# Pool engine: regrouping the semaphore waits around the expert-row scatters, the row-id update and the per-tile output scatters

A Trainium2 kernel in raw Bass, reviewed for correctness before it was run.

## The reference

~~~python
import numpy as np
import jax
import jax.numpy as jnp
def _softmax(x, axis=-1):
    return jax.nn.softmax(x, axis=axis)
def _gelu(x):
    return jax.nn.gelu(x, approximate=True)
def _silu(x):
    return jax.nn.silu(x)
def _sigmoid(x):
    return jax.nn.sigmoid(x)
def _layernorm(x, axis=-1, eps=1e-05):
    m = jnp.mean(x, axis=axis, keepdims=True)
    v = jnp.var(x, axis=axis, keepdims=True)
    return (x - m) / jnp.sqrt(v + eps)
def _scatter_add(tgt, idx, src, axis=0):
    return tgt.at[idx].add(src)
def _segment_sum(src, seg, n):
    return jax.ops.segment_sum(src, seg, n)
kernel_name = 'mk_pixart_resid_d1_seqx_r8_8ba66b'
def setup_inputs(seed: int=0):
    np.random.seed(seed)
    _w = jnp.asarray
    def _rec_inputs():
        import jax
        import jax.numpy as jnp
        _rk = jax.random.key(seed)
        x = -0.0002928 + 1 * jax.random.normal(jax.random.fold_in(_rk, 1), (128, 64, 128), jnp.float32)
        _lenS = 64 - jax.random.randint(jax.random.fold_in(_rk, 7), (128,), 0, max(1, 64 // 4) + 1, jnp.int32)
        _lenS2 = 64 - jax.random.randint(jax.random.fold_in(_rk, 8), (128,), 0, max(1, 64 // 4) + 1, jnp.int32)
        cond_1024 = 0.000887014 + 1.03683 * jax.random.normal(jax.random.fold_in(_rk, 11), (128, 128), jnp.float32)
        _ctx_1024P = jax.random.normal(jax.random.fold_in(_rk, 12), (128, 16, 128), jnp.float32)
        _ctx_1024c = jax.random.dirichlet(jax.random.fold_in(_rk, 512), 0.3 * jnp.ones((16,), jnp.float32), (128, 64))
        _ctx_1024t = jnp.einsum('bsk,bkd->bsd', _ctx_1024c, _ctx_1024P)
        _ctx_1024t = _ctx_1024t * jax.lax.rsqrt(jnp.mean(jnp.square(_ctx_1024t)) + 1e-12) * 0.953939
        ctx_1024 = -0.000761806 + 0.999296 * (_ctx_1024t + 0.3 * jax.random.normal(jax.random.fold_in(_rk, 612), (128, 64, 128), jnp.float32))
        return (x, cond_1024, ctx_1024)
    x, cond_1024, ctx_1024 = _rec_inputs()
    def _L0_xcond_setup():
        import jax, jax.numpy as jnp
        import numpy as np
        import math
        B, S, CTX, D, H, DH = (2, 256, 32, 128, 16, 64)
        INNER = H * DH
        DFF = 4 * D
        def layernorm(x, eps=1e-05):
            m = jnp.mean(x, axis=-1, keepdims=True)
            v = jnp.var(x, axis=-1, keepdims=True)
            return (x - m) * jax.lax.rsqrt(v + eps)
        def adaln(x, t, w, b):
            emb = t @ w + b
            scale, shift = jnp.split(emb, 2, axis=-1)
            return layernorm(x) * (1.0 + scale) + shift
        def mha(xq, ctx, wq, wk, wv, wo, bo):
            b, sq, _ = xq.shape
            sk = ctx.shape[1]
            q = (xq @ wq).reshape(b, sq, H, DH).transpose(0, 2, 1, 3)
            k = (ctx @ wk).reshape(b, sk, H, DH).transpose(0, 2, 1, 3)
            v = (ctx @ wv).reshape(b, sk, H, DH).transpose(0, 2, 1, 3)
            scores = jnp.einsum('bhqd,bhkd->bhqk', q, k) / math.sqrt(DH)
            attn = jax.nn.softmax(scores, axis=-1)
            out = jnp.einsum('bhqk,bhkd->bhqd', attn, v)
            out = out.transpose(0, 2, 1, 3).reshape(b, sq, INNER)
            return out @ wo + bo
        def glu_ff(x, w1, b1, w2, b2):
            u = x @ w1 + b1
            a, gate = jnp.split(u, 2, axis=-1)
            return a * jax.nn.gelu(gate, approximate=False) @ w2 + b2
        key = jax.random.key(seed)
        ks = jax.random.split(key, 24)
        s = 1.0 / math.sqrt(D)
        def n(k, shape, scale=1.0):
            return jax.random.normal(k, shape, dtype=jnp.float32) * scale
        return {'x': n(ks[0], (B, S, D)), 't': n(ks[1], (B, 1, D)), 'context': n(ks[2], (B, CTX, D)), 'attn1_wq': n(ks[3], (D, INNER), s), 'attn1_wk': n(ks[4], (D, INNER), s), 'attn1_wv': n(ks[5], (D, INNER), s), 'attn1_wo': n(ks[6], (INNER, D), s), 'attn1_bo': n(ks[7], (D,), 0.01), 'attn2_wq': n(ks[8], (D, INNER), s), 'attn2_wk': n(ks[9], (D, INNER), s), 'attn2_wv': n(ks[10], (D, INNER), s), 'attn2_wo': n(ks[11], (INNER, D), s), 'attn2_bo': n(ks[12], (D,), 0.01), 'ff_w1': n(ks[13], (D, 2 * DFF), s), 'ff_b1': n(ks[14], (2 * DFF,), 0.01), 'ff_w2': n(ks[15], (DFF, D), 1.0 / math.sqrt(DFF)), 'ff_b2': n(ks[16], (D,), 0.01), 'norm1_w': n(ks[17], (D, 2 * D), s), 'norm1_b': n(ks[18], (2 * D,), 0.01), 'norm2_w': n(ks[19], (D, 2 * D), s), 'norm2_b': n(ks[20], (2 * D,), 0.01), 'norm3_w': n(ks[21], (D, 2 * D), s), 'norm3_b': n(ks[22], (2 * D,), 0.01)}
    _L0_xcond_all = _L0_xcond_setup()
    _L0_xcond_in = {k: v for k, v in _L0_xcond_all.items() if k in ('attn1_wq', 'attn1_wk', 'attn1_wv', 'attn1_wo', 'attn1_bo', 'attn2_wq', 'attn2_wk', 'attn2_wv', 'attn2_wo', 'attn2_bo', 'ff_w1', 'ff_b1', 'ff_w2', 'ff_b2', 'norm1_w', 'norm1_b', 'norm2_w', 'norm2_b', 'norm3_w', 'norm3_b')}
    del _L0_xcond_all
    def _L0_ffn_setup():
        import jax, jax.numpy as jnp
        import numpy as np
        TOP_K = 2
        key = jax.random.key(seed)
        k1, k2, k3, k4 = jax.random.split(key, 4)
        B, S, H, F, E = (2, 256, 128, 352, 8)
        hidden_states = jax.random.normal(k1, (B, S, H), dtype=jnp.float32)
        wqkv = jax.random.normal(k2, (3 * E, H), dtype=jnp.float32) * 0.02
        w1 = jax.random.normal(k3, (E, 2 * F, H), dtype=jnp.float32) * 0.02
        w2 = jax.random.normal(k4, (E, H, F), dtype=jnp.float32) * 0.02
        return {'hidden_states': hidden_states, 'wqkv': wqkv, 'w1': w1, 'w2': w2}
    _L0_ffn_all = _L0_ffn_setup()
    _L0_ffn_in = {k: v for k, v in _L0_ffn_all.items() if k in ('wqkv', 'w1', 'w2')}
    del _L0_ffn_all
    return {'x': x, 'cond_1024': cond_1024, 'ctx_1024': ctx_1024, 'L0_xcond_attn1_wq': _L0_xcond_in['attn1_wq'], 'L0_xcond_attn1_wk': _L0_xcond_in['attn1_wk'], 'L0_xcond_attn1_wv': _L0_xcond_in['attn1_wv'], 'L0_xcond_attn1_wo': _L0_xcond_in['attn1_wo'], 'L0_xcond_attn1_bo': _L0_xcond_in['attn1_bo'], 'L0_xcond_attn2_wq': _L0_xcond_in['attn2_wq'], 'L0_xcond_attn2_wk': _L0_xcond_in['attn2_wk'], 'L0_xcond_attn2_wv': _L0_xcond_in['attn2_wv'], 'L0_xcond_attn2_wo': _L0_xcond_in['attn2_wo'], 'L0_xcond_attn2_bo': _L0_xcond_in['attn2_bo'], 'L0_xcond_ff_w1': _L0_xcond_in['ff_w1'], 'L0_xcond_ff_b1': _L0_xcond_in['ff_b1'], 'L0_xcond_ff_w2': _L0_xcond_in['ff_w2'], 'L0_xcond_ff_b2': _L0_xcond_in['ff_b2'], 'L0_xcond_norm1_w': _L0_xcond_in['norm1_w'], 'L0_xcond_norm1_b': _L0_xcond_in['norm1_b'], 'L0_xcond_norm2_w': _L0_xcond_in['norm2_w'], 'L0_xcond_norm2_b': _L0_xcond_in['norm2_b'], 'L0_xcond_norm3_w': _L0_xcond_in['norm3_w'], 'L0_xcond_norm3_b': _L0_xcond_in['norm3_b'], 'L0_ffn_wqkv': _L0_ffn_in['wqkv'], 'L0_ffn_w1': _L0_ffn_in['w1'], 'L0_ffn_w2': _L0_ffn_in['w2']}
def reference(x, cond_1024, ctx_1024, L0_xcond_attn1_wq, L0_xcond_attn1_wk, L0_xcond_attn1_wv, L0_xcond_attn1_wo, L0_xcond_attn1_bo, L0_xcond_attn2_wq, L0_xcond_attn2_wk, L0_xcond_attn2_wv, L0_xcond_attn2_wo, L0_xcond_attn2_bo, L0_xcond_ff_w1, L0_xcond_ff_b1, L0_xcond_ff_w2, L0_xcond_ff_b2, L0_xcond_norm1_w, L0_xcond_norm1_b, L0_xcond_norm2_w, L0_xcond_norm2_b, L0_xcond_norm3_w, L0_xcond_norm3_b, L0_ffn_wqkv, L0_ffn_w1, L0_ffn_w2):
    import jax
    import jax.numpy as jnp
    def _L0_xcond_ref(x, t, context, attn1_wq, attn1_wk, attn1_wv, attn1_wo, attn1_bo, attn2_wq, attn2_wk, attn2_wv, attn2_wo, attn2_bo, ff_w1, ff_b1, ff_w2, ff_b2, norm1_w, norm1_b, norm2_w, norm2_b, norm3_w, norm3_b):
        import jax, jax.numpy as jnp
        import numpy as np
        import math
        B, S, CTX, D, H, DH = (2, 256, 32, 128, 16, 64)
        INNER = H * DH
        DFF = 4 * D
        def layernorm(x, eps=1e-05):
            m = jnp.mean(x, axis=-1, keepdims=True)
            v = jnp.var(x, axis=-1, keepdims=True)
            return (x - m) * jax.lax.rsqrt(v + eps)
        def adaln(x, t, w, b):
            emb = t @ w + b
            scale, shift = jnp.split(emb, 2, axis=-1)
            return layernorm(x) * (1.0 + scale) + shift
        def mha(xq, ctx, wq, wk, wv, wo, bo):
            b, sq, _ = xq.shape
            sk = ctx.shape[1]
            q = (xq @ wq).reshape(b, sq, H, DH).transpose(0, 2, 1, 3)
            k = (ctx @ wk).reshape(b, sk, H, DH).transpose(0, 2, 1, 3)
            v = (ctx @ wv).reshape(b, sk, H, DH).transpose(0, 2, 1, 3)
            scores = jnp.einsum('bhqd,bhkd->bhqk', q, k) / math.sqrt(DH)
            attn = jax.nn.softmax(scores, axis=-1)
            out = jnp.einsum('bhqk,bhkd->bhqd', attn, v)
            out = out.transpose(0, 2, 1, 3).reshape(b, sq, INNER)
            return out @ wo + bo
        def glu_ff(x, w1, b1, w2, b2):
            u = x @ w1 + b1
            a, gate = jnp.split(u, 2, axis=-1)
            return a * jax.nn.gelu(gate, approximate=False) @ w2 + b2
        h1 = adaln(x, t, norm1_w, norm1_b)
        x = mha(h1, h1, attn1_wq, attn1_wk, attn1_wv, attn1_wo, attn1_bo) + x
        h2 = adaln(x, t, norm2_w, norm2_b)
        x = mha(h2, context, attn2_wq, attn2_wk, attn2_wv, attn2_wo, attn2_bo) + x
        h3 = adaln(x, t, norm3_w, norm3_b)
        x = glu_ff(h3, ff_w1, ff_b1, ff_w2, ff_b2) + x
        return x
    def _L0_ffn_ref(hidden_states, wqkv, w1, w2):
        import jax, jax.numpy as jnp
        import numpy as np
        TOP_K = 2
        b, s, h = hidden_states.shape
        E = w1.shape[0]
        mixed = hidden_states @ wqkv.T
        q, k, v = jnp.split(mixed, 3, axis=-1)
        q = q.astype(jnp.float32)
        k = k.astype(jnp.float32)
        v = v.astype(jnp.float32)
        attn = jax.nn.softmax(q[..., :, None] * k[..., None, :], axis=-1)
        logits = jnp.einsum('bsej,bsj->bse', attn, v).reshape(-1, E)
        top_logits, idx = jax.lax.top_k(logits, TOP_K)
        scores = jax.nn.softmax(top_logits.astype(jnp.float32), axis=-1).astype(hidden_states.dtype)
        N = b * s
        x = hidden_states.reshape(N, h)
        token_ids = jnp.repeat(jnp.arange(N), TOP_K)
        expert_ids = idx.reshape(-1)
        x_rep = x[token_ids]
        out = jnp.zeros_like(x_rep)
        for e in range(E):
            h1 = x_rep @ w1[e].T
            a, g = jnp.split(h1, 2, axis=-1)
            he = jax.nn.silu(a) * g @ w2[e].T
            out = out + jnp.where((expert_ids == e)[:, None], he, jnp.zeros((), out.dtype))
        out = out * scores.reshape(-1, 1)
        combined = out.reshape(N, TOP_K, h).sum(axis=1)
        return combined.reshape(b, s, h)
    x = x + _L0_xcond_ref(_layernorm(x, axis=-1), cond_1024[:, None, :], ctx_1024, L0_xcond_attn1_wq, L0_xcond_attn1_wk, L0_xcond_attn1_wv, L0_xcond_attn1_wo, L0_xcond_attn1_bo, L0_xcond_attn2_wq, L0_xcond_attn2_wk, L0_xcond_attn2_wv, L0_xcond_attn2_wo, L0_xcond_attn2_bo, L0_xcond_ff_w1, L0_xcond_ff_b1, L0_xcond_ff_w2, L0_xcond_ff_b2, L0_xcond_norm1_w, L0_xcond_norm1_b, L0_xcond_norm2_w, L0_xcond_norm2_b, L0_xcond_norm3_w, L0_xcond_norm3_b)
    x = x + _L0_ffn_ref(_layernorm(x, axis=-1), L0_ffn_wqkv, L0_ffn_w1, L0_ffn_w2)
    return x
_drawn_inputs = setup_inputs
def setup_inputs(seed=0):
    import zlib
    import numpy as np
    out = dict(_drawn_inputs(seed))
    spreads = {}
    factors = {'L0_xcond_attn1_bo': 8.0,
     'L0_xcond_attn2_bo': 8.0,
     'L0_xcond_ff_b1': 8.0,
     'L0_xcond_ff_b2': 8.0,
     'L0_xcond_norm1_b': 4.968,
     'L0_xcond_norm2_b': 8.0,
     'L0_xcond_norm3_b': 8.0,
     'L0_ffn_wqkv': 8.0,
     'L0_ffn_w1': 8.0,
     'L0_ffn_w2': 8.0}
    for name, (base, spread) in spreads.items():
        noise = np.random.default_rng([zlib.crc32(name.encode()), seed]).standard_normal(out[name].shape)
        drawn = base * np.exp(spread * noise) if base else spread * noise
        out[name] = jnp.asarray(drawn.astype(out[name].dtype))
    for name, factor in factors.items():
        out[name] = (out[name] * factor).astype(out[name].dtype)
    return out
~~~

## The kernel before

This version passed the check below.

Parts that the change does not touch are left out, as marked.

~~~python
from contextlib import ExitStack
from itertools import count
import concourse.bass as bass
from concourse import mybir
F32 = mybir.dt.float32
F32R = mybir.dt.float32r
U32 = mybir.dt.uint32
ALU = mybir.AluOpType
ACT = mybir.ActivationFunctionType
AX_X = mybir.AxisListType.X
P = 128
EPS = 1e-5
def pixart_block_moe(nc, t_in, out):
    x_d, cond_d, ctx_d = t_in["x"], t_in["cond_1024"], t_in["ctx_1024"]
    B, S, D = x_d.shape
    assert D == P and ctx_d.shape[1] == S == 64
    INNER = t_in["L0_xcond_attn1_wq"].shape[1]
    DH = 64
    H = INNER // DH
    HG = 8
    DFF = t_in["L0_xcond_ff_w2"].shape[0]
    FT = DFF // P
    E, F2, _ = t_in["L0_ffn_w1"].shape
    F = F2 // 2
    CT = 512
    NT = CT // P
    NC = B * S // CT
    SCALE = float(DH) ** -0.5
    UNITS = 2 * H // HG
# ... lines 30 to 34 left out
    emb_s = nc.dram_tensor("emb_s", [B, 6 * D], F32).ap()
    emb_v = emb_s.rearrange("(c t s) (n k) -> c n s t k", t=NT, s=2, n=3)
    x1_s = nc.dram_tensor("x1_s", [NC, P, NT, D], F32).ap()
    xn_s = nc.dram_tensor("xn_s", [NC, P, NT, D], F32).ap()
    y1_s = nc.dram_tensor("y1_s", [NC, P, NT, D], F32).ap()
    u_s = nc.dram_tensor("u_s", [NC, P, NT, D], F32).ap()
    GROUPS = ((0, 12), (12, NC))
    NG = len(GROUPS)
    RW = 132
    REG = [(b - a) * CT + P for a, b in GROUPS]
    OFF = [0, E * REG[0] + P]
    TB = 8
    BODIES = [-(-((b - a) * 2 * NT + E - 1) // TB) for a, b in GROUPS]
    START = [0, BODIES[0], BODIES[0] + BODIES[1]]
    TILES = TB * START[2]
    WS = 2 * F + 3 * P
    rows_s = nc.dram_tensor("rows_s", [OFF[1] + E * REG[1] + P, RW], F32).ap()
    y2_s = nc.dram_tensor("y2_s", [2 * B * S, D], F32).ap()
    y2_v = y2_s.rearrange("(k c p t) d -> k c p (t d)", k=2, c=NC, p=P)
    ctx = ExitStack()
    with ctx:
        def sem(name):
            return ctx.enter_context(nc.semaphore(name))
        def sb(name, shape, dt=F32, where=ctx):
            return where.enter_context(nc.sbuf_tensor(name, shape, dt))
# ... lines 60 to 93 left out
        with ExitStack() as phase_a:
# ... lines 95 to 100 left out
            WR = sa("WR", [P, 2, 3 * E], F32R)
# ... lines 102 to 146 left out
        with ExitStack() as phase_b:
            def sbb(name, shape, dt=F32):
                return sb(name, shape, dt, phase_b)
            WE = sbb("WE", [P, E, WS])
# ... lines 151 to 160 left out
            TMX = TB * BODIES[0]
# ... lines 162 to 165 left out
        psum = [ctx.enter_context(nc.psum_tensor(f"ps{i}", [P, CT], F32)) for i in range(8)]
# ... lines 167 to 169 left out
        RINGS = ([*psum[5:7], psT, psH, *psS], [*psum[5:7], psT, psH, *psS], [*psum[5:7], psT, psH], [*psum[5:7], psH])
# ... lines 171 to 223 left out
        block = ctx.enter_context(nc.Block())
        def mm3(ps, w, m, first=True, last=True, add=False):
            for n, (i, j) in enumerate([(1, 0), (0, 1), (0, 0)]):
                mm = nc.tensor.matmul(ps, w(i), m(j), start=(first and n == 0), stop=(last and n == 2))
            return mm
        def f32(ap):
            return ap.bitcast(F32)
        SR = [psum[i] for i in range(4)]
# ... lines 232 to 241 left out
        NSU = len(tiles)
        t_of = {t: n for n, t in enumerate(tiles)}
        RS = 21
        EXPERTS = {(NC + 1, 2): (0, 2), (NC + 1, 3): (2, 5), (NC + 2, 0): (5, E)}
        def ok(c):
            return not isinstance(c, int) or 0 <= c < NC
        def first(c):
            return isinstance(c, int) and c == 0
        def c_last(c):
# ... lines 251 to 272 left out
        EARLY = 2
# ... lines 274 to 277 left out
        STAGES = (((2, 1, "ln2", hx_hi[1]), (4, 1, "context", cx_lo), (6, 3, "backf", x1_done)),
# ... lines 279 to 306 left out
        def _(sp):
# ... lines 308 to 340 left out
            def ln_x(c):
                sp.wait_ge(nrm[0], c + 1)
                sp.dma_start(xn_s[c], x_in[:]).then_inc(st_xn, 16)
                sp.wait_ge(mods[0], 2 * c + 2)
                if not first(c):
                    load_mod(c - 1, 1)
            def load_experts():
# ... lines 348 to 352 left out
            def round_(i):
# ... lines 354 to 395 left out
                if ok(i):
                    if not first(i):
                        sp.wait_ge(cx, i)
                    sp.dma_start(c_in[:], ctx_v[i]).then_inc(ld_c, 16)
# ... lines 400 to 409 left out
            def load_tiles(d):
                row_regs = [sp.alloc_register(f"row{next(serial)}") for r in range(TB)]
                for k in range(TB // 4):
                    sp.reg_load(row_regs[4 * k:4 * k + 4], rowtab[0:1, 4 * k:4 * k + 4] if isinstance(d, int) and d == 0
                                else rowtab[0:1, bass.ds(TB * d + 4 * k, 4)])
                for r in range(TB):
                    if not first(d):
                        sp.wait_ge(y_cp, TB * d + r - TB + 1)
                        sp.wait_ge(tg_cp, TB * d + r - TB + 1)
                    at = sp.snap(row_regs[r], donate=True, min_val=0, max_val=rows_s.shape[0] - P)
                    sp.dma_start(xr[:, r, :], rows_s[bass.ds(at, P), :]).then_inc(xl[r], 16)
                for r in range(TB):
                    sp.free_register(row_regs[r])
            def load_cb(c, q, nth):
                if nth is not None:
                    sp.wait_ge(st_cb[q], 16 * nth)
                for k in range(2):
# ... lines 427 to 434 left out
            sp.wait_ge(tb_done, 1)
            sp.wait_ge(st_rows, 16 * 2 * NT * GROUPS[0][1])
            sp.wait_ge(st_pad, 16 * E)
            sp.wait_ge(st_dm, 16 * NG)
# ... lines 439 to 442 left out
            sp.wait_ge(tb_done, 2)
            sp.wait_ge(st_rows, 16 * 2 * NT * NC)
            sp.wait_ge(st_pad, 2 * 16 * E)
            assert GROUPS[0][1] == 3 * (BODIES[1] - 1)
            load_tiles(START[1])
            all_y(0)
            for q in range(3):
                load_cb(q, q, None)
            with sp.Fori(1, BODIES[1] - 1) as b:
                load_tiles(b + START[1])
# ... lines 453 to 460 left out
            for q in range(4):
                load_cb(GROUPS[1][0] + q, q, None if q == 3 else BODIES[1] - 1)
            for q in range(4):
                store_cb(GROUPS[1][0] + q, q, 1 if q == 3 else BODIES[1])
# ... lines 465 to 467 left out
        def _(pe):
# ... lines 469 to 500 left out
            def keys(i, u, h):
# ... lines 502 to 508 left out
                src = hk if a == 0 else cT
                mm3(key_bank(u, h)[:], lambda k: Mw[a][:, k, g * HG + h, :], lambda k: src[:, k, :]).then_inc(k_done, 1)
            def scores(i, u, p):
                n = 4 * seq(i, u) + p
# ... lines 513 to 518 left out
                HH = HG // 2
# ... lines 520 to 534 left out
            def weigh(i, u, p):
# ... lines 536 to 544 left out
                for s in range(2):
                    for par in range(2):
                        rows = slice(64 * par, 64 * par + 64)
                        mm = nc.tensor.matmul(pst[par][:].rearrange("p (h r k) -> p h r k", h=4, r=2)[:, :, s, :],
                                              tm[rows, (par + s) % 2, p, :],
                                              pt[rows, p % 2, :].rearrange("p (h r k) -> p h r k", h=4, r=2)[:, :, s, :],
                                              start=True, stop=True)
                        if s == 1:
# ... lines 553 to 570 left out
            def back(c, ready, done):
                pe.wait_ge(ready, c + 1)
                turn4(psM, done, lambda k: oT[:, k * P:(k + 1) * P])
            def ln_turn(c, k):
                pe.wait_ge(*((nrm[3], c + 1) if k == 3 else (mods[k], 2 * c + 2)))
                turn4(psM, hx[k], lambda t: rows[:, 0, t, 0:D] if k == 3 else (h1 if k == 0 else htm)[:, t, :])
            def glu_up(c, f):
                n = FT * c + f
                if not (isinstance(n, int) and n < 1):
                    pe.wait_ge(glu, n)
                for bank, col in ((psS[0], f * P), (psS[1], DFF + f * P)):
                    mm = mm3(bank[:], lambda k: W1[:, k, col:col + P], lambda k: h3[:, k, :])
                mm.then_inc(ff_done, 1)
            def glu_down(c, f):
                pe.wait_ge(glu_lo, FT * c + f + 1)
                mm3(psM[:], lambda k: W2[:, k, f, :], lambda k: gl[:, k, :], first=f == 0, last=f == FT - 1).then_inc(f2_done, 1)
            def router(c):
                for t in range(NT):
                    mm = mm3(psM[:, t * 3 * E:(t + 1) * 3 * E], lambda k: h3[:, k, t * P:(t + 1) * P], lambda k: WR[:, k, :])
                mm.then_inc(rm_done, 1)
            def place(c):
# ... lines 592 to 615 left out
            def slot(i, u):
# ... lines 617 to 647 left out
                if last:
                    weigh(li, lu, 3)
                def misc(lag, stage, evacuated=None):
                    if ok(i - lag):
                        if last and evacuated is None:
                            for w in t_free(li, lu, 3):
                                wait(w)
# ... lines 655 to 657 left out
                def turn_context(c):
                    pe.wait_ge(ld_c, 16 * (c + 1))
                    turn4(psM, cx, lambda k: c_in[:, k, :])
                glu_here = u == 3 and ok(i - 2)
                if glu_here and here:
                    pe.wait_ge(sub_done, 4 * seq(i, u) + 4)
                stages = STAGES[u]
                if u == 3 and not glu_here and ok(i):
                    pe.wait_ge(o_out[0], i + 1)
                    if last:
                        pe.wait_ge(pt_done, 4 * seq(li, lu) + 4)
                    turn4(psT, back1, lambda k: oT[:, k * P:(k + 1) * P])
                for h in range(HG):
                    if then:
                        next_key(h)
                    if glu_here and h == 2:
# ... lines 674 to 676 left out
                        if ok(i):
                            pe.wait_ge(o_out[0], i + 1)
                            if last:
                                pe.wait_ge(pt_done, 4 * seq(li, lu) + 4)
                            turn4(psT, back1, lambda k: oT[:, k * P:(k + 1) * P])
                    for k, (at, lag, name, _) in enumerate(stages):
                        if at == h:
                            misc(lag, {"ln1": lambda c: ln_turn(c, 0), "ln2": lambda c: ln_turn(c, 1),
                                       "ln3": lambda c: ln_turn(c, 2), "ln4": lambda c: ln_turn(c, 3),
                                       "context": turn_context, "router": router, "place": place,
                                       "back2": lambda c: back(c, o_out[1], back2),
                                       "backf": lambda c: back(c, f2_out, backf)}[name],
                                 None if not any(ok(i - l) for _, l, _, _ in stages[:k]) else sum(ok(i - l) for _, l, _, _ in stages[:k]))
                    if last and h >= 2:
                        project(li, lu, h - 2)
# ... lines 692 to 705 left out
            pe.wait_ge(mods[0], 2)
            turn4(psM, hx[0], lambda t: h1[:, t, :])
            for h in range(HG):
                keys(0, 0, h)
            rounds(pe, lambda i: [slot(i, u) for u in range(4)])
            WEf = WE[:].rearrange("p e f -> p (e f)")
            bA, bG, bX, bU, bY = (psum[0], psum[1]), (psum[3], psum[4]), psum[5], psum[6], (psum[7], psum[2])
# ... lines 713 to 715 left out
            def turn_x(n, r, nth):
                pe.wait_ge(xl[r], 16 * nth)
                if not first(n):
                    pe.wait_ge(xt_cp, n)
                nc.tensor.transpose(bX[:, 0:P], xr[:, r, 0:D], ident[:]).then_inc(xt_pe, 1)
            def up(n, r, v):
                pe.wait_ge(xt_cp, n + 1)
                if not (isinstance(n, int) and n < 2):
                    pe.wait_ge(sil_done, n - 1)
                    pe.wait_ge(u_done2, n - 1)
                nc.tensor.matmul(bA[r % 2][:, 0:F], xT[:, r % 2, :], WEf[:, bass.ds(v, F)], start=True, stop=True)
                nc.tensor.matmul(bG[r % 2][:, 0:F], xT[:, r % 2, :], WEf[:, bass.ds(v + F, F)], start=True, stop=True).then_inc(up_pe, 1)
            def turn_u(n, r):
                pe.wait_ge(u_done2, n + 1)
                if not first(n):
                    pe.wait_ge(ut_cp, n)
                for k in range(3):
                    mm = nc.tensor.transpose(bU[:, k * P:(k + 1) * P], ux[:, r % 2, k * P:(k + 1) * P], ident[:])
                mm.then_inc(ut_pe, 1)
            def down(n, r, v):
                pe.wait_ge(ut_cp, n + 1)
                if not (isinstance(n, int) and n < 2):
                    pe.wait_ge(y_cp, n - 1)
                for k in range(3):
                    mm = nc.tensor.matmul(bY[r % 2][:, 0:D], uT[:, r % 2, k * P:(k + 1) * P], WEf[:, bass.ds(v + 2 * F + k * P, P)],
                                          start=k == 0, stop=k == 2)
                mm.then_inc(y_pe, 1)
            def tiles_pe(d, last=False):
                regs = [pe.alloc_register(f"w{next(serial)}") for r in range(TB)]
                for k in range(TB // 4):
                    pe.reg_load(regs[4 * k:4 * k + 4], wtab[0:1, bass.ds(TB * d + 4 * k, 4)] if not isinstance(d, int)
                                else wtab[0:1, TB * d + 4 * k:TB * d + 4 * k + 4])
                vs = [expert(reg) for reg in regs]
                if not first(d):
                    earlier = [pe.snap(kept[k], min_val=0, max_val=(E - 1) * WS) for k in range(2)]
                for r in range(TB):
                    n = TB * d + r
                    up(n, r, vs[r])
                    if not (last and r == TB - 1):
                        turn_x(n + 1, (r + 1) % TB, d + 1 + (r + 1) // TB)
                    if not (first(d) and r < 1):
                        turn_u(n - 1, r - 1)
                    if not (first(d) and r < 2):
                        down(n - 2, r, vs[r - 2] if r >= 2 else earlier[r])
                if last:
                    turn_u(TILES - 1, TB - 1)
                    for r in (TB - 2, TB - 1):
                        down(TB * d + r, r, vs[r])
# ... lines 764 to 781 left out
        def _(act):
# ... lines 783 to 839 left out
            def ln_hi(c, k):
                act.wait_ge(hx[k], c + 1)
                if k == 2 and not first(c):
                    act.wait_ge(rm_done, c)
                if k < 2:
# ... lines 845 to 876 left out
            def rows_copy(c):
                act.wait_ge(nrm[3], c + 1)
                copy(rows[:, 1, :, 0:D], rows[:, 0, :, 0:D]).then_inc(rw_cp, 1)
            def gate_exp(c):
                act.wait_ge(rk, RS * c + 12)
# ... lines 882 to 891 left out
            def tm_split(c):
                act.wait_ge(mods[0], 2 * c + 2)
                if not first(c):
                    act.wait_ge(t_done, 8 * seq(c, 0))
                copy(h_tm[:, 0], h1[:]).then_inc(tm_done, 1)
# ... lines 897 to 899 left out
            def slot(i, u):
# ... lines 901 to 913 left out
                if last:
                    weigh_hi(li, lu, 3)
                hooks = {0: ((1, 0, tm_split), (3, 1, lambda c: ln_hi(c, 1)), (5, 1, context)),
                         1: ((5, 3, lambda c: ln_hi(c, 3)), (6, 3, rows_copy), (8, 3, mix_out)),
                         2: ((3, 2, lambda c: ln_hi(c, 2)), (5, 2, lambda c: glu_act(c, 0)), (6, 2, lambda c: glu_split(c, 0)),
                             (0, 3, router_exp), (8, -1, lambda c: ln_hi(c, 0))),
                         3: ((1, 3, gate_exp),)}[u]
                for h in range(HG + 1):
                    for at, lag, stage in hooks:
                        if at == h and ok(i - lag):
                            stage(i - lag)
# ... lines 925 to 938 left out
            for h in range(HG):
                keys_hi(0, 0, h)
            rounds(act, lambda i: [slot(i, u) for u in range(4)])
            bA, bX, bY = (psum[0], psum[1]), psum[5], (psum[7], psum[2])
            def copy_x(n, r):
# ... lines 944 to 952 left out
            def weigh_y(n, r, nth):
                act.wait_ge(y_pe, n + 1)
                if not first(nth):
                    act.wait_ge(st_yo[r], 16 * nth)
                nc.scalar.activation(yo[:, r, :], bY[r % 2][:, 0:D], ACT.Copy, scale=xr[:, r, D:D + 1]).then_inc(y_cp, 1)
            def tiles_act(d, last=False):
                for r in range(TB):
# ... lines 960 to 962 left out
                    silu(n, r)
                    if not (first(d) and r < 2):
                        weigh_y(n - 2, (r - 2) % TB, d if r >= 2 else d - 1)
            copy_x(0, 0)
# ... lines 967 to 970 left out
            tiles_act(START[2] - 1, last=True)
            weigh_y(TILES - 2, TB - 2, START[2] - 1)
            weigh_y(TILES - 1, TB - 1, START[2] - 1)
        @block.vector
        def _(dve):
# ... lines 976 to 979 left out
            for n, tile in enumerate(tiles):
# ... lines 981 to 996 left out
                else:
                    op = nc.vector.tensor_scalar(emb[:, tile[1], 0:D], ps[:, 0:D], 1.0, None, ALU.add)
                op.then_inc(su_dve, 1)
            dve.wait_ge(su_act, NSU + 1)
            tensor(W1[:, 1, :], raw1[:], f32(W1[:, 0, :]), ALU.subtract).then_inc(su_dve, 1)
            dve.wait_ge(su_act, NSU + 2)
            tensor(W2[:, 1], raw2[:], f32(W2[:, 0]), ALU.subtract).then_inc(su_dve, 1)
            def heads(ap):
                return ap.rearrange("p (h k) -> p h k", h=HG)
            def peak(i, u, p):
                n = 4 * seq(i, u) + p
# ... lines 1008 to 1017 left out
            def ln_stats(k, c, src):
# ... lines 1019 to 1026 left out
                dve.wait_ge(stat[k], z + 7)
                nc.vector.tensor_scalar(v[:, 4, :], v[:, 0, :], 0.5, None, ALU.mult).then_inc(stat[k], 1)
                nc.vector.scalar_tensor_tensor(v[:, 3, :], v[:, 1, :], D / 4.0, v[:, 1, :], ALU.mult, ALU.mult).then_inc(stat[k], 1)
                dve.wait_ge(stat[k], z + 9)
                tensor(v[:, 0, :], v[:, 2, :], v[:, 3, :], ALU.add).then_inc(stat[k], 1)
                dve.wait_ge(stat[k], z + 10)
                nc.vector.tensor_scalar(v[:, 5, :], v[:, 0, :], 1.0 / D, None, ALU.mult).then_inc(stat[k], 1)
                nc.vector.tensor_scalar(v[:, 6, :], v[:, 0, :], 1.0 / D, EPS, ALU.mult, ALU.add).then_inc(stat[k], 1)
            def ln_norm(k, src, dst):
# ... lines 1036 to 1042 left out
            def ln1(c):
# ... lines 1044 to 1046 left out
                dve.wait_ge(ld_mod[0], 32 * c + 32)
                if not first(c):
                    dve.wait_ge(hx[0], c)
                    dve.wait_ge(tm_done, c)
# ... lines 1051 to 1055 left out
            def ln_lo(c, k):
                dve.wait_ge(hx_hi[k], 2 * c + 2 if k == 0 else c + 1)
                dst = hk if k == 0 else h3
                tensor(dst[:, 1, :], psM[:], f32(dst[:, 0, :]), ALU.subtract).then_inc(hx_lo[k], 1)
            tiles3 = lambda ap: ap.rearrange("p (t d) -> p t d", t=NT)
            def after_attn1(c):
                dve.wait_ge(back1, c + 1)
# ... lines 1063 to 1092 left out
            def norm4(c):
                dve.wait_ge(rstd[3], c + 1)
                if not first(c):
                    dve.wait_ge(st_rows, 16 * 2 * NT * c)
                    dve.wait_ge(hx[3], c)
                ln_norm(3, tmp, rows[:, 0, :, 0:D])
            def glu_mul(c, f):
                dve.wait_ge(gel, FT * c + f + 1)
# ... lines 1101 to 1118 left out
            PTE = [P, NT, E]
            def over(ap):
                return ap.unsqueeze(2).broadcast_to(PTE)
            def rstep(c, n, op):
                op.then_inc(rk, 1)
# ... lines 1124 to 1146 left out
            def place_out(c):
# ... lines 1148 to 1155 left out
                rstep(c, 19, nc.vector.tensor_reduce(ridf[:], rsel[:], AX_X, ALU.add))
                if not first(c):
                    dve.wait_ge(st_rows, 16 * 2 * NT * c)
                nc.vector.tensor_copy(ridx[:], ridf[:]).then_inc(rt_idx, 1)
            def gates(c):
                dve.wait_ge(rt_ge, c + 1)
                rstep(c, 20, nc.vector.tensor_scalar(rden[:], rdf[:], 1.0, None, ALU.add))
                rstep(c, 21, nc.vector.reciprocal(rows[:, 0, :, D], rden[:]))
                tensor(rows[:, 1, :, D], rdf[:], rows[:, 0, :, D], ALU.mult).then_inc(rt_gate, 1)
            tbn = [0]
            def tstep(op):
# ... lines 1167 to 1169 left out
            def table_a(g):
                n = CT * (GROUPS[g][1] - GROUPS[g][0]) // P
                dve.wait_ge(pl_out, NC if g else GROUPS[0][1] + 1)
                dve.wait_ge(o_done, 4 * NC)
                tstep(nc.vector.tensor_scalar(tb3[0:1, 3, 0:n], jj[0:1, 0:n], float(P), None, ALU.mult))
                nc.vector.tensor_tensor(tb1[0:1, :, 0:n], cnt[0:1].unsqueeze(2).broadcast_to([1, E, n]),
                                        tb3[0:1, 3, 0:n].unsqueeze(1).broadcast_to([1, E, n]), ALU.is_gt).then_inc(tb, 1)
# ... lines 1177 to 1208 left out
            def slot(i, u):
# ... lines 1210 to 1227 left out
                def stats3(c):
                    dve.wait_ge(y2_done, c + 1)
                    ln_stats(2, c, tmp)
                hooks = {0: ((5, 1, context), (7, 3, after_glu)),
                         1: ((3, 2, after_attn2), (4, 2, stats3), (5, 3, lambda c: ln_lo(c, 3)), (6, 2, norm3), (8, -1, ln1_stats)),
                         2: ((2, 3, router_sum), (4, 3, router_dot), (3, 2, lambda c: ln_lo(c, 2)), (4, -1, ln1), (6, 2, lambda c: glu_mul(c, 0)), (7, 2, lambda c: glu_split_lo(c, 0)), (8, -1, lambda c: ln_lo(c, 0)), (8, 3, top_first)),
                         3: ((2, 3, place_out), (3, 0, after_attn1), (4, 0, stats2), (6, 3, gates), (7, 0, norm2))}[u]
                for h in range(HG + 1):
                    if u == 3 and ok(i - 2) and h in (3, 5, 7):
                        glu_mul(i - 2, h // 2)
                    if u == 3 and ok(i - 2) and h in (4, 6, 8):
                        glu_split_lo(i - 2, h // 2 - 1)
                    for at, lag, stage in hooks:
                        if at == h and ok(i - lag):
                            stage(i - lag)
# ... lines 1243 to 1252 left out
            ln_lo(0, 0)
            rounds(dve, lambda i: [slot(i, u) for u in range(4)])
            bG, bU = (psum[3], psum[4]), psum[6]
            def gate_mul(n, r):
# ... lines 1257 to 1265 left out
            def combine(q, nth, done):
# ... lines 1267 to 1269 left out
                tensor(cb[q][0][:], cb[q][0][:], cb[q][2][:], ALU.add).then_inc(cb_done[q], 1)
            def tiles_dve(d, table=False, b=None):
                for r in range(TB):
                    n = TB * d + r
                    if not (first(d) and r < 1):
                        copy_u(n - 1, r - 1)
                    gate_mul(n, r)
# ... lines 1277 to 1282 left out
                    if table and r == 7:
                        table_d(1)
                    if b is not None and r >= TB - 3:
                        combine(r - TB + 3, b + 1, 3 * b + r - TB + 4)
            TABLE = START[1] - 4
# ... lines 1288 to 1295 left out
            tiles_dve(START[2] - 1)
            copy_u(TILES - 1, TB - 1)
            for q in range(4):
                combine(q, 1 if q == 3 else BODIES[1], 3 * (BODIES[1] - 1) + q + 1)
        @block.gpsimd
        def _(pool):
            nc.gpsimd.memset(ident[:], 0.0).then_inc(identity, 1)
            pool.wait_ge(identity, 1)
            nc.gpsimd.affine_select(out=ident[:], in_=ident[:], compare_op=ALU.not_equal, fill=1.0, base=0,
                                    pattern=[[-1, P]], channel_multiplier=1).then_inc(identity, 1)
            nc.gpsimd.memset(allone[:], 1.0).then_inc(made, 1)
            nc.gpsimd.memset(tri[:], 1.0).then_inc(made, 1)
            nc.gpsimd.memset(mc[:], 0.0).then_inc(rx, 1)
            nc.gpsimd.memset(zrow[:], 0.0).then_inc(made, 1)
            nc.gpsimd.memset(rows[:], 0.0).then_inc(made, 1)
            nc.gpsimd.memset(chunk_ids[:], CT).then_inc(made, 1)
            pool.wait_ge(made, 5)
            nc.gpsimd.affine_select(out=tri[:], in_=tri[:], compare_op=ALU.is_gt, fill=0.0, base=0,
                                    pattern=[[1, P]], channel_multiplier=-1).then_inc(made, 1)
            nc.gpsimd.memset(zrow[:].bitcast(U32)[:, D + 1:D + 2], 2 * B * S).then_inc(made, 1)
            rows_u, xr_u = rows[:].bitcast(U32), xr[:].bitcast(U32)
            def number(dst, pattern, start, by):
                n = [count for _, count in pattern]
                size = int(n[0] * (n[1] if len(n) > 1 else 1))
                src = iot[:, 0:size] if len(n) == 1 else iot[:, 0:size].rearrange("p (a b) -> p a b", a=n[0])
                nc.gpsimd.iota(src, pattern=pattern, base=start, channel_multiplier=by).then_inc(made, 1)
                made_n[0] += 1
                pool.wait_ge(made, made_n[0])
                nc.gpsimd.tensor_copy(dst, src).then_inc(made, 1)
                made_n[0] += 1
                pool.wait_ge(made, made_n[0])
# ... lines 1327 to 1329 left out
            for g in range(NG):
                number(base[:, g, :], [[REG[g], E]], OFF[g], 0)
                number(padbase[:, g, :], [[REG[g], E]], OFF[g], 1)
            number(idf[:], [[B * S, 2], [1, NT]], 0, NT)
            for g in range(NG):
                nc.gpsimd.dma_start(rows_s[OFF[g] + E * REG[g]:OFF[g] + E * REG[g] + P, :], zrow[:]).then_inc(st_dm, 16)
            pool.wait_ge(consts, 3)
            pool.wait_ge(emb_w, 16)
            tensor = nc.gpsimd.tensor_tensor
            def prob(i, u, p):
                pool.wait_ge(rec_done, 4 * seq(i, u) + p + 1)
                v = pr[:, p, :].rearrange("p (h k) -> p h k", h=HG)
                tensor(v, v, sm[:, p, :].unsqueeze(2).broadcast_to([P, HG, 64]), ALU.mult).then_inc(prob_done, 1)
            def ln_rstd(k, c):
                pool.wait_ge(stat[k], 12 * c + 12)
                tensor(lv[k][:, 7, :], lv[k][:, 6, :], half[:], ALU.pow).then_inc(rstd[k], 1)
            def ln1_rstd(c):
                v = lv[0]
                pool.wait_ge(stat[0], 12 * c + 12)
                tensor(v[:, 7, :], v[:, 6, :], half[:], ALU.pow).then_inc(rstd[0], 1)
                pool.wait_ge(rstd[0], 5 * c + 1)
                tensor(v[:, 8, :], v[:, 5, :], v[:, 7, :], ALU.mult).then_inc(rstd[0], 1)
                pool.wait_ge(rstd[0], 5 * c + 2)
                tensor(v[:, 9, :], v[:, 8, :], v[:, 7, :], ALU.mult).then_inc(rstd[0], 1)
                pool.wait_ge(rstd[0], 5 * c + 3)
                tensor(v[:, 10, :], v[:, 9, :], eps[:], ALU.add).then_inc(rstd[0], 1)
                pool.wait_ge(rstd[0], 5 * c + 4)
                tensor(v[:, 11, :], v[:, 10, :], half[:], ALU.pow).then_inc(rstd[0], 1)
            def modulate(c, k):
                pool.wait_ge(nrm[k], c + 1)
                pool.wait_ge(ld_mod[k], 32 * c + 32)
                tensor(htm[:], htm[:], mod[:, :, 0:D], ALU.mult).then_inc(mods[k], 1)
                pool.wait_ge(mods[k], 2 * c + 1)
                tensor(htm[:], htm[:], mod[:, :, D:2 * D], ALU.add).then_inc(mods[k], 1)
            def add_x(c):
                pool.wait_ge(nrm[2], c + 1)
                pool.wait_ge(ld_xa, 16 * c + 16)
                tensor(tmp[:], tmp[:], res[:], ALU.add).then_inc(u_done, 1)
            def pairs(ap, axis):
                return ap.unsqueeze(axis).broadcast_to([P, NT, E, E])
            def router_qk(c):
                pool.wait_ge(mix_cp, c + 1)
                tensor(qk4, pairs(mixed[:, :, 0:E], 3), pairs(mixed[:, :, E:2 * E], 2), ALU.mult).then_inc(rt_qk, 1)
            def router_sub(c):
                pool.wait_ge(rt_peak, c + 1)
                tensor(qk4, qk4, pairs(rt_max, 3), ALU.subtract).then_inc(rt_sub, 1)
            def router_mul(c):
                pool.wait_ge(rt_tot, c + 1)
                tensor(qk4, qk4, pairs(mixed[:, :, 2 * E:3 * E], 2), ALU.mult).then_inc(rt_mul, 1)
            def router_out(c):
                pool.wait_ge(rt_dotted, c + 1)
                pool.wait_ge(rt_rec, c + 1)
                if not first(c):
                    pool.wait_ge(rk, RS * (c - 1) + 7)
                tensor(rt_o[:], rt_dot, rt_sum, ALU.mult).then_inc(rt_done, 1)
            def row_ids(c):
                if first(c):
                    pool.wait_ge(made, made_n[0])
                else:
                    pool.wait_ge(st_rows, 16 * 2 * NT * c)
                tensor(rows_u[:, :, :, D + 1], idf[:], rows_u[:, :, :, D + 2], ALU.add).then_inc(rt_id, 1)
                pool.wait_ge(rt_id, 2 * c + 1)
                tensor(idf[:], idf[:], chunk_ids[:], ALU.add).then_inc(rt_id, 1)
            def scatter(c, ks, ts):
                pool.wait_ge(rt_idx, c + 1)
                pool.wait_ge(rt_gate, c + 1)
                pool.wait_ge(rt_id, 2 * c + 2)
                pool.wait_ge(nrm[3], c + 1)
                pool.wait_ge(rw_cp, c + 1)
                for k in ks:
                    for t in ts:
                        nc.gpsimd.indirect_dma_start(rows_s, bass.IndirectOffsetOnAxis(ap=ridx[:, k, t:t + 1], axis=0), rows[:, k, t, :], None).then_inc(st_rows, 16)
            def pads(g):
                pool.wait_ge(tb_pad, g + 1)
                for e in range(E):
                    nc.gpsimd.indirect_dma_start(rows_s, bass.IndirectOffsetOnAxis(ap=pidx[:, e:e + 1], axis=0), zrow[:], None).then_inc(st_pad, 16)
            def slot(i, u):
                here, last, then = live(i, u), live(*before(i, u)), live(*after(i, u))
                li, lu = before(i, u)
                for p in range(NT):
                    if u == 2 and p == 1 and ok(i - 3):
                        router_sub(i - 3)
                hooks = {0: ((4, 4, lambda c: scatter(c, (0,), (2, 3))), (6, 4, lambda c: scatter(c, (1,), (2, 3))), (8, 3, lambda c: ln_rstd(3, c))),
                         1: ((4, 2, lambda c: ln_rstd(2, c)), (7, 2, lambda c: modulate(c, 2)), (7, 2, add_x), (8, -1, ln1_rstd), (8, 3, router_qk)),
                         2: ((2, 3, router_mul), (4, 3, router_out)),
                         3: ((4, 3, row_ids), (5, 0, lambda c: ln_rstd(1, c)), (7, 3, lambda c: scatter(c, (0, 1), (0, 1))), (8, 0, lambda c: modulate(c, 1)))}[u]
                for h in range(HG + 1):
                    if h < NT and here:
                        prob(i, u, h)
                    for at, lag, stage in hooks:
                        if at == h and ok(i - lag):
                            stage(i - lag)
                if isinstance(i, int) and i == NC + 1 and u == 2:
                    pads(0)
            ln1_rstd(0)
            rounds(pool, lambda i: [slot(i, u) for u in range(4)])
            scatter(NC - 1, (0,), (2, 3))
            scatter(NC - 1, (1,), (2, 3))
            pool.wait_ge(eu_act, 4 * E)
            nc.gpsimd.memset(WE[F - 2 * P:, :, 2 * F + 2 * P:WS], 0.0).then_inc(w_pad, 1)
            pool.wait_ge(w_pad, 1)
            nc.gpsimd.memset(ux[:, :, F:3 * P], 0.0).then_inc(w_pad, 1)
            def tag(n, r, nth):
                pool.wait_ge(xl[r], 16 * (nth + 1))
                if not first(nth):
                    pool.wait_ge(st_yo[r], 16 * nth)
                tensor(tg[:, r:r + 1], xr_u[:, r, D + 1:D + 2], xr_u[:, r, D + 2:D + 3], ALU.add).then_inc(tg_cp, 1)
            def scatter_y(n, r):
                pool.wait_ge(y_cp, n + 1)
                pool.wait_ge(tg_cp, n + 1)
                nc.gpsimd.indirect_dma_start(y2_s, bass.IndirectOffsetOnAxis(ap=tg[:, r:r + 1], axis=0), yo[:, r, :], None,
                                             bounds_check=bound, oob_is_err=False).then_inc(st_yo[r], 16)
            def tiles_pool(d, last=False):
                for r in range(TB):
                    n = TB * d + r
                    if not (last and r >= TB - 2):
                        tag(n + 2, (r + 2) % TB, d + (r + 2) // TB)
                    if not (first(d) and r < 2):
                        scatter_y(n - 2, (r - 2) % TB)
            bound = pool.snap(2 * B * S - 1)
            tag(0, 0, 0)
            tag(1, 1, 0)
            tiles_pool(0)
            with pool.Fori(1, START[1] - 3) as d:
                tiles_pool(d)
            pads(1)
            with pool.Fori(START[1] - 3, START[2] - 1) as d:
                tiles_pool(d)
            tiles_pool(START[2] - 1, last=True)
            scatter_y(TILES - 2, TB - 2)
            scatter_y(TILES - 1, TB - 1)
_INS = ["x", "cond_1024", "ctx_1024", "L0_xcond_attn1_wq", "L0_xcond_attn1_wk", "L0_xcond_attn1_wv",
        "L0_xcond_attn1_wo", "L0_xcond_attn1_bo", "L0_xcond_attn2_wq", "L0_xcond_attn2_wk", "L0_xcond_attn2_wv",
        "L0_xcond_attn2_wo", "L0_xcond_attn2_bo", "L0_xcond_ff_w1", "L0_xcond_ff_b1", "L0_xcond_ff_w2",
        "L0_xcond_ff_b2", "L0_xcond_norm1_w", "L0_xcond_norm1_b", "L0_xcond_norm2_w", "L0_xcond_norm2_b",
        "L0_xcond_norm3_w", "L0_xcond_norm3_b", "L0_ffn_wqkv", "L0_ffn_w1", "L0_ffn_w2"]
def kernel(**inputs):
    import numpy as _np
    import concourse.bacc as _bacc
    from concourse import mybir as _mybir
    from concourse.bass_utils import run_bass_kernel_spmd as _run
    nc = _bacc.Bacc("TRN2", target_bir_lowering=False, num_devices=1)
    arrays, t_in = {}, {}
    for name in _INS:
        a = _np.ascontiguousarray(inputs[name])
        arrays[f"in_{name}_dram"] = a
        t_in[name] = nc.dram_tensor(f"in_{name}_dram", a.shape, _mybir.dt.from_np(a.dtype), kind="ExternalInput").ap()
    out = nc.dram_tensor("out_dram", inputs["x"].shape, _mybir.dt.float32, kind="ExternalOutput").ap()
    pixart_block_moe(nc, t_in, out)
    r = _run(nc, [arrays], core_ids=[0])
    return r.results[0]["out_dram"]
~~~

## The change

The Pool engine sends routed rows to DRAM with indirect DMAs, and each group of DMAs used to repeat its own semaphore waits directly in front of it. The change gathers those waits ahead of a Pool tensor instruction. For a chunk this is the `idf` advance in `rows_ready`; for a tile it is the `tag` addition. The indirect DMAs then follow with no waits of their own, and the second half of a chunk's scatters relies on what Pool has already observed. Added waits on `rt_id` keep the `idf` update ordered with the next chunk and with the start of the expert phase.

~~~diff
--- before.py
+++ after.py
@@ -1385,21 +1385,25 @@
             def row_ids(c):
                 if first(c):
                     pool.wait_ge(made, made_n[0])
                 else:
+                    pool.wait_ge(rt_id, 2 * c)
                     pool.wait_ge(st_rows, 16 * 2 * NT * c)
                 tensor(rows_u[:, :, :, D + 1], idf[:], rows_u[:, :, :, D + 2], ALU.add).then_inc(rt_id, 1)
-                pool.wait_ge(rt_id, 2 * c + 1)
-                tensor(idf[:], idf[:], chunk_ids[:], ALU.add).then_inc(rt_id, 1)
-            def scatter(c, ks, ts):
+            def rows_ready(c):
                 pool.wait_ge(rt_idx, c + 1)
                 pool.wait_ge(rt_gate, c + 1)
-                pool.wait_ge(rt_id, 2 * c + 2)
+                pool.wait_ge(rt_id, 2 * c + 1)
                 pool.wait_ge(nrm[3], c + 1)
                 pool.wait_ge(rw_cp, c + 1)
-                for k in ks:
-                    for t in ts:
-                        nc.gpsimd.indirect_dma_start(rows_s, bass.IndirectOffsetOnAxis(ap=ridx[:, k, t:t + 1], axis=0), rows[:, k, t, :], None).then_inc(st_rows, 16)
+                tensor(idf[:], idf[:], chunk_ids[:], ALU.add).then_inc(rt_id, 1)
+            def scatter(k, t):
+                for n in (t, t + 1):
+                    nc.gpsimd.indirect_dma_start(rows_s, bass.IndirectOffsetOnAxis(ap=ridx[:, k, n:n + 1], axis=0), rows[:, k, n, :], None).then_inc(st_rows, 16)
+            def scatter_first(c):
+                rows_ready(c)
+                scatter(0, 0)
+                scatter(1, 0)
             def pads(g):
                 pool.wait_ge(tb_pad, g + 1)
                 for e in range(E):
                     nc.gpsimd.indirect_dma_start(rows_s, bass.IndirectOffsetOnAxis(ap=pidx[:, e:e + 1], axis=0), zrow[:], None).then_inc(st_pad, 16)
@@ -1408,12 +1412,12 @@
                 li, lu = before(i, u)
                 for p in range(NT):
                     if u == 2 and p == 1 and ok(i - 3):
                         router_sub(i - 3)
-                hooks = {0: ((4, 4, lambda c: scatter(c, (0,), (2, 3))), (6, 4, lambda c: scatter(c, (1,), (2, 3))), (8, 3, lambda c: ln_rstd(3, c))),
+                hooks = {0: ((4, 4, lambda c: scatter(0, 2)), (6, 4, lambda c: scatter(1, 2)), (8, 3, lambda c: ln_rstd(3, c))),
                          1: ((4, 2, lambda c: ln_rstd(2, c)), (7, 2, lambda c: modulate(c, 2)), (7, 2, add_x), (8, -1, ln1_rstd), (8, 3, router_qk)),
                          2: ((2, 3, router_mul), (4, 3, router_out)),
-                         3: ((4, 3, row_ids), (5, 0, lambda c: ln_rstd(1, c)), (7, 3, lambda c: scatter(c, (0, 1), (0, 1))), (8, 0, lambda c: modulate(c, 1)))}[u]
+                         3: ((4, 3, row_ids), (5, 0, lambda c: ln_rstd(1, c)), (7, 3, scatter_first), (8, 0, lambda c: modulate(c, 1)))}[u]
                 for h in range(HG + 1):
                     if h < NT and here:
                         prob(i, u, h)
                     for at, lag, stage in hooks:
@@ -1422,31 +1426,34 @@
                 if isinstance(i, int) and i == NC + 1 and u == 2:
                     pads(0)
             ln1_rstd(0)
             rounds(pool, lambda i: [slot(i, u) for u in range(4)])
-            scatter(NC - 1, (0,), (2, 3))
-            scatter(NC - 1, (1,), (2, 3))
+            scatter(0, 2)
+            scatter(1, 2)
             pool.wait_ge(eu_act, 4 * E)
+            pool.wait_ge(rt_id, 2 * NC)
             nc.gpsimd.memset(WE[F - 2 * P:, :, 2 * F + 2 * P:WS], 0.0).then_inc(w_pad, 1)
             pool.wait_ge(w_pad, 1)
             nc.gpsimd.memset(ux[:, :, F:3 * P], 0.0).then_inc(w_pad, 1)
             def tag(n, r, nth):
                 pool.wait_ge(xl[r], 16 * (nth + 1))
                 if not first(nth):
                     pool.wait_ge(st_yo[r], 16 * nth)
                 tensor(tg[:, r:r + 1], xr_u[:, r, D + 1:D + 2], xr_u[:, r, D + 2:D + 3], ALU.add).then_inc(tg_cp, 1)
-            def scatter_y(n, r):
-                pool.wait_ge(y_cp, n + 1)
-                pool.wait_ge(tg_cp, n + 1)
+            def scatter_y(r):
                 nc.gpsimd.indirect_dma_start(y2_s, bass.IndirectOffsetOnAxis(ap=tg[:, r:r + 1], axis=0), yo[:, r, :], None,
                                              bounds_check=bound, oob_is_err=False).then_inc(st_yo[r], 16)
             def tiles_pool(d, last=False):
                 for r in range(TB):
                     n = TB * d + r
+                    earlier = not (first(d) and r < 2)
+                    if earlier:
+                        pool.wait_ge(y_cp, n - 1)
+                        pool.wait_ge(tg_cp, n - 1)
                     if not (last and r >= TB - 2):
                         tag(n + 2, (r + 2) % TB, d + (r + 2) // TB)
-                    if not (first(d) and r < 2):
-                        scatter_y(n - 2, (r - 2) % TB)
+                    if earlier:
+                        scatter_y((r - 2) % TB)
             bound = pool.snap(2 * B * S - 1)
             tag(0, 0, 0)
             tag(1, 1, 0)
             tiles_pool(0)
@@ -1455,10 +1462,12 @@
             pads(1)
             with pool.Fori(START[1] - 3, START[2] - 1) as d:
                 tiles_pool(d)
             tiles_pool(START[2] - 1, last=True)
-            scatter_y(TILES - 2, TB - 2)
-            scatter_y(TILES - 1, TB - 1)
+            for n in (TILES - 2, TILES - 1):
+                pool.wait_ge(y_cp, n + 1)
+                pool.wait_ge(tg_cp, n + 1)
+                scatter_y(n % TB)
 _INS = ["x", "cond_1024", "ctx_1024", "L0_xcond_attn1_wq", "L0_xcond_attn1_wk", "L0_xcond_attn1_wv",
         "L0_xcond_attn1_wo", "L0_xcond_attn1_bo", "L0_xcond_attn2_wq", "L0_xcond_attn2_wk", "L0_xcond_attn2_wv",
         "L0_xcond_attn2_wo", "L0_xcond_attn2_bo", "L0_xcond_ff_w1", "L0_xcond_ff_b1", "L0_xcond_ff_w2",
         "L0_xcond_ff_b2", "L0_xcond_norm1_w", "L0_xcond_norm1_b", "L0_xcond_norm2_w", "L0_xcond_norm2_b",
~~~

## The check

The check is the build for the chip, then a run in the instruction-level simulator with its race detector on. The run must end, and the outputs must be finite and agree with the reference within bounds. The ways it can end:

A. it passes
B. a data race: two accesses to the same memory (SBUF, PSUM or DRAM) that nothing orders, a PSUM bank conflict among them
C. a semaphore race: a wait that different increments can meet, or an increment or clear that is not ordered with a wait and can change what the wait sees
D. deadlock or hang: instructions wait on each other for ever, whether the build finds the cycle, the simulator stops, or the run times out
E. NaN or inf turns up in an output or on the way
F. wrong values: finite, but they differ from the reference by more than the check allows
G. a read of memory that was never written or still holds another tile's data, or an access out of bounds
H. the build refuses the kernel: no space, an operand or instruction that the hardware rules do not allow, or a check of the builder such as low-precision accumulation
I. the chip stops the program with an error

## The review, before the run

**Scatter operands, chunk phase.** `scatter` reads `ridx` (DVE) and `rows`. In `rows`, DVE writes the normalised data and gates, ACT writes the copy at k=1, and Pool writes the id column.
- `rows_ready(c)` still waits for all five: `rt_idx` c+1, `rt_gate` c+1, `rt_id` 2c+1, `nrm[3]` c+1 and `rw_cp` c+1.
- It sits at the same hook as before, slot 3, h=7, lag 3.
- `rt_id` falling from 2c+2 to 2c+1 is enough, because the DMAs read the id column and never `idf`.
- The second half, `scatter(0, 2)` and `scatter(1, 2)`, runs at slot 0 of the next round. Pool has already passed those waits in program order.
- The last chunk's second half follows `rounds`, as before.

**`rt_id` counts.**
- `row_ids(c)` makes 2c+1 and `rows_ready(c)` makes 2c+2.
- The `idf` read for chunk c needs the previous advance, and the new `pool.wait_ge(rt_id, 2 * c)` gives that.
- The advance needs the read to be over, and the 2c+1 wait gives that.
- All visible increments come from Pool, and each is waited for before the next, so no wait can be met by the wrong one.
- Totals reach 2·16 = 32, matching `2 * NC`.

**Reuse of `rows` and `ridx`.** Each chunk still issues 2·4 = 8 DMAs: four in `scatter_first` and two at each later hook. The `16 * 2 * NT * c` waits in `row_ids`, `norm4` and `place_out` therefore keep their meaning. Chunk c-1's last scatter is at round c+3, slot 0, and `row_ids(c)` is at round c+3, slot 3.

**Phase change.** `idf` may share space with expert-phase buffers. The scatter used to wait for 2c+2, so completion of the last rows also implied that the advance was complete. That implication is gone. `pool.wait_ge(rt_id, 2 * NC)` now precedes the `WE` and `ux` memsets and every `tag`. SP's later `load_tiles` calls wait on `tg_cp`, so they inherit it. The first body's loads visibly wait only for twelve chunks' rows, so the old order did not protect them either.

**Tile phase values.** The old `scatter_y(n - 2, …)` waited for n-1 on `y_cp` and `tg_cp`, and the new code waits for n-1. At d=0, r=2 that is 1. At r<2 in later bodies it is 8d+r-1. Slots are still `(r - 2) % TB`. In the tail, `n % TB` gives 6 and 7.

**`tg` and `yo` columns.** `tag(n+2)` writes column (r+2)%8 while the DMA reads (r-2)%8, which differ for TB=8. The older reader of that column, tile n-6, is covered by the `st_yo` wait in `tag`.

**Deadlock.** Pool now holds `tag(n+2)` until y(n-2) is done.
- y(n-2) needs PE's `turn_x(n+1)`, hence the load of tile n+1.
- On `tg_cp` and `y_cp` that load waits for counts ≥ n-6, while n+2 tags are already issued.
- ACT's `st_yo` wait is for tile n-10, scattered at iteration n-8.
- The state at `pads(1)` is the same as before, and so is the order around `all_y(0)`.

**Least trust.** The DMAs now stand behind a compute instruction that may carry the last wait: `rw_cp` in `rows_ready`, or `xl`/`st_yo` in `tag`. If a Pool DMA could overtake that instruction's wait, `scatter(1, 0)` would race ACT's `rows_copy`. The Trainium skill's "GPSIMD Engine Reference" says Q7 cores generate the descriptors for Pool DMAs, and its "PSUM — Partial Sum Buffer" page calls the GpSimd queue strict FIFO. Together these keep the DMA behind the wait. Pool's lack of a completion barrier between instructions does no harm: the DMAs do not read the preceding tensor's output, and older Pool outputs are waited for through `rt_id` and `tg_cp`.

**Numerics and space.** Arithmetic, shapes and dtypes are unchanged. No buffer is added, and the waits in the rolled rounds are fewer.

Chances: A 74, B 12, C 4, D 4, E 1, F 2, G 1, H 1, I 1.

Forecast: A.

## The result

The version passed the check. It also gave the right result on a Trainium2 chip.

## An earlier try

An earlier version of this change failed with a data race:

~~~text
RaceCondition: Serialization hazard (Pool instruction with Q7 core 6 writing SBUF partitions 96-111 then Pool instruction with Q7 core 0 writing SBUF partitions 96-111): the earlier instruction is Pool instruction #719 and engine Pool is only synchronized with Pool instructions through #718 when the current instruction issues; two Q7 cores both reading, or both writing, the same 16 SBUF partitions at the same time can corrupt data and hang the Pool engine (seen on trn2 hardware). Make the Pool engine wait for the earlier instruction's completion before it issues the current one.
Earlier instruction:
I-12454 :  PL TensorTensor wait:S[rw_cp]>=16 out=[dt.uint32@idf_set:[[8, 128], [1, 8]]] in=[dt.uint32@idf_set:[[8, 128], [1, 8]], dt.uint32@chunk_ids_set:[[8, 128], [1, 8]]] op=AluOpType.add  update:S[rt_id]++1
Current instruction:
I-12480 :  PL Memset wait:S[eu_act]>=32 out=[dt.float32@WE_set+836544:[[8704, 32], [1088, 8], [1, 128]]] mode=Const constant=0  update:S[w_pad]++1
~~~

From that version to this one:

~~~diff
--- before.py
+++ after.py
@@ -1424,18 +1424,19 @@
                         if at == h and ok(i - lag):
                             stage(i - lag)
                 if isinstance(i, int) and i == NC + 1 and u == 2:
                     pads(0)
             ln1_rstd(0)
             rounds(pool, lambda i: [slot(i, u) for u in range(4)])
             scatter(0, 2)
             scatter(1, 2)
             pool.wait_ge(eu_act, 4 * E)
+            pool.wait_ge(rt_id, 2 * NC)
             nc.gpsimd.memset(WE[F - 2 * P:, :, 2 * F + 2 * P:WS], 0.0).then_inc(w_pad, 1)
             pool.wait_ge(w_pad, 1)
             nc.gpsimd.memset(ux[:, :, F:3 * P], 0.0).then_inc(w_pad, 1)
             def tag(n, r, nth):
                 pool.wait_ge(xl[r], 16 * (nth + 1))
                 if not first(nth):
                     pool.wait_ge(st_yo[r], 16 * nth)
                 tensor(tg[:, r:r + 1], xr_u[:, r, D + 1:D + 2], xr_u[:, r, D + 2:D + 3], ALU.add).then_inc(tg_cp, 1)
             def scatter_y(r):
~~~

## Why

**The wait before the expert phase decides the outcome.** The earlier try differs from this version by one line, `pool.wait_ge(rt_id, 2 * NC)`, and failed with a Pool serialization hazard.
- The tool names the earlier instruction as a `TensorTensor` with `wait:S[rw_cp]>=16` on `idf_set`. NC = 128·64/512 = 16, so this is the `idf` advance of the last chunk, c = 15.
- The current instruction is the `Memset` at `WE_set+836544`. F − 2P = 96 and 2F + 2P = 960, and 96·8704 + 960 = 836544. It covers partitions 96 to 127.

The two instructions write different tensors. The hazard is in who writes which partitions. In the full-height add, Q7 core 6 writes partitions 96-111. In the memset that starts at partition 96, core 0 writes them. Pool was "only synchronized with Pool instructions through #718", one short of the add.

The old `scatter` waited for `rt_id` at 2c+2, so Pool had seen the add finish before it reached the memset. The change lowers that to 2c+1 and puts the add after the wait, which removes the guarantee for the last chunk. `row_ids(15)` makes 31 and `rows_ready(15)` makes 32, and 2·NC = 32 is exactly that completion. A threshold of 31 would already be met before the add, and would by this account leave the hazard (not run).

**The next chunk's read of `idf`.** `row_ids(c)` reads what `rows_ready(c - 1)` wrote. The new `pool.wait_ge(rt_id, 2 * c)` orders them, since chunk c−1 ends at 2c. The `pool.wait_ge(rt_id, 2 * c + 1)` in `rows_ready` keeps the overwrite behind the read. Leaving out the 2c wait was not run, so whether the detector would object is open.

**DMAs with no waits of their own.** The five waits of `rows_ready` come earlier on the same queue. The message shows the last of them, `rw_cp`, attached to the `idf` add, so the DMAs rely on being behind that add. They do not read its output. Eight DMAs per chunk still make the `16 * 2 * NT * c` thresholds right. Had the waits been placed after `scatter(0, 0)`, those DMAs, which read the k=0 rows, could have read `ridx` or `rows` before DVE wrote the row indices or the gates (not run).

**Tile phase.** Iteration n waits for n−1 on `y_cp` and `tg_cp`, the values the old `scatter_y(n - 2, …)` used. `tag(n+2)` fills column (r+2)%8 while the DMA reads (r−2)%8. That column's former reader, tile n−6, was scattered at iteration n−4 and is covered by `st_yo`.

**No cycle in the tile phase.** In Pool's order the `y_cp` wait now precedes `tag(n+2)`. ACT's y(n−2) follows PE's `turn_x(n+1)`, which waits for the load of tile n+1. On `y_cp` and `tg_cp` that load needs counts of n−6, and n+2 tags are already issued.

**What stays open.** For the chunks, and for all tiles but the last four, the waits now come before a tensor instruction instead of directly before the DMA. The pass shows that the detector accepts this order, but no run tries the version with one of the moved waits missing. No timing is shown, so any gain from the regrouping is unknown.

## On a chip

The version also gave the right result on a Trainium2 chip, but one correct run does not show that every timing of the Q7 cores is safe. The Trainium skill's "GPSIMD Engine Reference" says that consecutive Pool instructions are no barrier between those cores, so a missing completion wait can stay hidden in a run. For the hazard of the earlier try, the tool text reports corruption and hangs seen on trn2 hardware; no chip run of that try is shown.

## The review in hindsight

The forecast was right. The deciding step was the count "Totals reach 2·16 = 32, matching `2 * NC`", together with seeing that the lowered wait removed a completion guarantee which the new line before the `WE` memset restores.

The reason given for that line missed the hazard that the earlier try shows. The review wrote that "`idf` may share space with expert-phase buffers", which the printed code does not settle, and treated the matter as reuse of memory by the expert phase. The hazard in the earlier try needs no shared bytes: a full-height add is followed by a memset starting at partition 96, so another core writes partitions 96-111.

The sentence "Pool's lack of a completion barrier between instructions does no harm" looked only at the operands of the DMAs and at older Pool outputs. It did not compare the start partitions of neighbouring Pool instructions. The slice `WE[F - 2 * P:, …]` with F = 352 gives 96, and could have been read off before any run.

The least-trusted place, the DMAs standing behind a waiting tensor instruction, held.

## What to carry to other kernels

When a Pool wait is lowered or moved, list every later Pool instruction that relied on it for completion, including those that touch other tensors. Then check that the threshold counts that very instruction's increment or a later Pool compute instruction's, as 32 does here and 31 would not.
